# A change to a kernel

A Trainium2 kernel in raw Bass. Each change is traced through the code before it is run; then its result is given, and at the end why.

## The inputs

From the reference program:

~~~python
kernel_name = 'mk_macaron_d4_jaxref_r8_6fdff7'
~~~

The reference program's inputs, by name, type and shape:

~~~text
L0_attn_inputs: float32 [16, 256, 128]
L0_attn_key_param_tokens: float32 [512, 128]
L0_attn_value_param_tokens: float32 [512, 128]
L0_ffn_router_w: float32 [8, 128]
L0_ffn_w1: float32 [8, 256, 128]
L0_ffn_b1: float32 [8, 256]
L0_ffn_w2: float32 [8, 128, 256]
L0_ffn_b2: float32 [8, 128]
L1_attn_Wq: float32 [128, 128]
L1_attn_bq: float32 [128]
L1_attn_Wk: float32 [128, 128]
L1_attn_bk: float32 [128]
L1_attn_Wv: float32 [128, 128]
L1_attn_bv: float32 [128]
L1_attn_Wo: float32 [128, 128]
L1_attn_bo: float32 [128]
L1_ffn_Wr: float32 [128, 2]
L1_ffn_br: float32 [2]
L1_ffn_Wg: float32 [128, 8]
L1_ffn_bg: float32 [8]
L1_ffn_W1: float32 [8, 128, 512]
L1_ffn_b1: float32 [8, 512]
L1_ffn_W2: float32 [8, 512, 128]
L1_ffn_b2: float32 [8, 128]
L1_ffn_D1: float32 [128, 512]
L1_ffn_d1b: float32 [512]
L1_ffn_D2: float32 [512, 128]
L1_ffn_d2b: float32 [128]
L2_attn_Wq: float32 [128, 128]
L2_attn_Wk: float32 [128, 128]
L2_attn_Wv: float32 [128, 128]
L2_attn_Wo: float32 [128, 128]
L2_ffn_router_weight: float32 [16, 128]
L2_ffn_router_bias: float32 [16]
L2_ffn_w_gate: float32 [16, 64, 128]
L2_ffn_w_up: float32 [16, 64, 128]
L2_ffn_w_down: float32 [16, 128, 64]
L3_attn_Wq: float32 [128, 128]
L3_attn_Wk: float32 [128, 128]
L3_attn_Wv: float32 [128, 128]
L3_ffn_W1: float32 [512, 128]
L3_ffn_b1: float32 [512]
L3_ffn_W2: float32 [128, 512]
L3_ffn_b2: float32 [128]
~~~

## The kernel

This version passes the check below. Parts that the changes do not touch are left out, as marked.

~~~python
from contextlib import ExitStack
import numpy as np
import concourse.bass as bass
from concourse import mybir
F32 = mybir.dt.float32
F32R = mybir.dt.float32r
U32 = mybir.dt.uint32
BF16 = mybir.dt.bfloat16
ALU = mybir.AluOpType
ACT = mybir.ActivationFunctionType
AX = mybir.AxisListType
P = 128
D = 128
B, T = 16, 256
TOK = B * T
CH = 512
NT = CH // P
NC = TOK // CH
# ... lines 19 to 25 left out
FF0 = dict(kind="ffn", name="ff0", n=16, ne=8, act=ACT.Gelu, route="softmax", coef=0.5)
PAT = dict(kind="pattention", name="pat", n=4, ne=1, act=ACT.Gelu, route=None, coef=1.0)
FF1 = dict(kind="ffn", name="ff1", n=36, ne=9, act=ACT.Relu, route="softmax_dense", coef=0.5)
AT1 = dict(kind="attention", name="at1", n=0, ne=0, act=None, route=None, coef=1.0, heads=16, per=2)
GLU = dict(kind="glu", name="glu", n=8, ne=8, act=ACT.Silu, route="grouped", coef=0.5)
AT2 = dict(kind="attention", name="at2", n=0, ne=0, act=None, route=None, coef=1.0, heads=1, per=1)
FF3 = dict(kind="ffn", name="ff3", n=4, ne=1, act=ACT.Gelu, route=None, coef=0.5)
RET = dict(kind="retention", name="ret", n=0, ne=0, act=None, route=None, coef=1.0)
LAYERS = [FF0, PAT, FF0, FF1, AT1, FF1, GLU, AT2, GLU, FF3, RET, FF3]
def columns(parts):
    at, out = 0, {}
# ... lines 37 to 48 left out
B_PIECE = WB_N // (3 * NC)
A_PIECE = WA_N // NC
assert B_PIECE * 3 * NC == WB_N and A_PIECE * NC == WA_N
C_COLS, C_N = columns([("ident", P), ("iota", 16), ("bias2", 16), ("b1_0", 16), ("b2_0", 8),
                       ("b1_1", 36), ("b2_1", 9), ("b1_3", 4), ("b2_3", 1), ("rb0", 1), ("rb1", 1), ("rb2", 1),
# ... lines 54 to 61 left out
GAIN_LAG, SCALE_LAG = 2, 2
# ... lines 63 to 72 left out
def twelve_sublayers(nc, x_in, w0, ws, wb, wa, w3, cst, sel, x_out, layers=LAYERS):
    NL = len(layers)
    with ExitStack() as ctx:
# ... lines 76 to 99 left out
        gain = sb("gain", [P, 2, CH])
        scaled = sb("scaled", [P, 2, CH])
        yT = sb("yT", [P, CH])
# ... lines 103 to 137 left out
        def const(name, rows=P, lo=0, hi=None):
            a, w = C_COLS[name]
            return consts[0:rows, a + lo:a + (w if hi is None else hi)]
        ident = const("ident")
        bank = [ctx.enter_context(nc.psum_tensor(f"bank{i}", [P, CH], F32)) for i in range(8)]
        h_bank = [bank[0], bank[1], bank[4]]
        y_bank = [bank[2], bank[3]]
# ... lines 145 to 153 left out
        x_stored = sem("x_stored")
        const_ready = sem("const_ready")
        stats_done, mean_done, eps_added, rstd_done = sem("stats_done"), sem("mean_done"), sem("eps_added"), sem("rstd_done")
        z_done, zT_done, zhi_done, zlo_done = sem("z_done"), sem("zT_done"), sem("zhi_done"), sem("zlo_done")
# ... lines 158 to 161 left out
        gain_mm, gain_done = sem("gain_mm"), sem("gain_done")
        y_done, scaled_done = sem("y_done"), sem("scaled_done")
        added = sem("added")
        yT_done, turned, x_done = sem("yT_done"), sem("turned"), sem("x_done")
# ... lines 166 to 180 left out
        def wait(eng, s, value):
            if isinstance(value, int) and value <= 0:
                return
            eng.wait_ge(s, value)
        def before(L, f):
            return sum(f(layers[i]) for i in range(L)) * NC
        TILES = [before(L, lambda y: y["n"] if y["kind"] in ("ffn",) else 0) for L in range(NL + 1)]
        ROUTED = [before(L, lambda y: 1 if y["route"] else 0) for L in range(NL + 1)]
        EXPERTS = [before(L, lambda y: y["ne"] if y["kind"] in ("ffn",) else 0) for L in range(NL + 1)]
        GAINS = [before(L, lambda y: y["ne"] if y["route"] else 0) for L in range(NL + 1)]
        ADDS = [before(L, lambda y: y["ne"] - 1 if y["kind"] == "ffn" and y["route"] else 0) for L in range(NL + 1)]
        PAIRS = [before(L, lambda y: y["n"] if y["kind"] == "glu" else 0) for L in range(NL + 1)]
        GLUS = [before(L, lambda y: 1 if y["kind"] == "glu" else 0) for L in range(NL + 1)]
        PATS = [before(L, lambda y: 1 if y["kind"] == "pattention" else 0) for L in range(NL + 1)]
        ATTS = [before(L, lambda y: 1 if y["kind"] == "attention" else 0) for L in range(NL + 1)]
        GROUPS = [before(L, lambda y: SEQ * y["heads"] // y["per"] if y["kind"] == "attention" else 0) for L in range(NL + 1)]
        RSTEPS = [before(L, lambda y: R_STEPS[y["route"]] if y["route"] else 0) for L in range(NL + 1)]
        class Job:
            def __init__(self, L, c, u, pair=0):
                self.L, self.c, self.u, self.pair, self.y = L, c, u, pair, layers[L]
                self.J = L * NC + c
# ... lines 202 to 205 left out
                self.experts = EXPERTS[L] + c * ne
                self.gains = GAINS[L] + c * ne
                self.adds = ADDS[L] + c * (ne - 1)
                self.rsteps = RSTEPS[L] + c * R_STEPS.get(self.y["route"], 0)
        def job_first(job):
            return isinstance(job.c, int) and job.c == 0
        def job_is_last(job):
            return job.L == NL - 1 and isinstance(job.c, int) and job.c == NC - 1
# ... lines 214 to 217 left out
        def turn(job, e):
            return (e + (job.u if job.y["ne"] % 2 else 0)) % 2
# ... lines 220 to 229 left out
        def tail(job, after, lag):
            return 0 if after is not None and joined(after) else lag
        YT = [before(L, lambda y: 0 if y["kind"] == "ffn" and y["route"] else 1) for L in range(NL + 1)]
        def each_job(eng, main):
            for L in range(NL):
                def pair(c0, number):
                    for u in range(2):
# ... lines 237 to 240 left out
                        elif isinstance(c0, int) and c0 == 0:
                            prev = Job(L - 1, NC - 1, 1) if L else None
                        else:
                            prev = Job(L, c0 - 1, 1)
                        if prev is not None and prev.y["kind"] == "retention":
                            prev = None
                        if isinstance(c, int) and c == NC - 1:
                            after = Job(L + 1, 0, 0) if L + 1 < NL else None
# ... lines 249 to 252 left out
                with eng.Fori(1, NC // 2 - 1) as i:
                    pair(i * 2, i)
                pair(NC - 2, NC // 2 - 1)
        def hook_names(after):
            names = list(HOOKS) if after is not None else ["fin"]
            return names if after is None or after.y["route"] else names[:5]
# ... lines 259 to 263 left out
        def retention_hooks(job, after):
            names = hook_names(after)
            return (names[:4], names[4:]) if after is not None and after.L == job.L else ([], names)
# ... lines 267 to 272 left out
        def hooks_at(job, after, places):
# ... lines 274 to 277 left out
            elif job.y["route"]:
                at = {**places, **LAST_AT[n]}
            else:
                at = DENSE_PE_AT if places is PE_AT else DENSE_TILE_AT
            return [[h for h in names if at.get(h) == k] for k in range(n)]
        def weights(job, part, k):
            name = job.y["name"]
            if name == "ff0":
                a = W0_COLS[f"{part}_{k // 2}"][0] + (k % 2) * P
                return w0_hi[:, a:a + P], w0_lo[:, a:a + P]
            if name == "ff3":
                a = (0 if part == "w1" else 512) + k * P
                return w3_hi[:, a:a + P], w3_lo[:, a:a + P]
            if name == "ff1":
# ... lines 292 to 294 left out
        def small(name, lo=0, hi=None):
            a, w = WS_COLS[name]
            s = slice(a + lo, a + (w if hi is None else hi))
            return ws_hi[:, s], ws_lo[:, s]
        def late(name, lo=0, hi=None):
            a, w = WA_COLS[name]
            s = slice(a + lo, a + (w if hi is None else hi))
            return wa_hi[:, s], wa_lo[:, s]
        def router(job):
            return {"ff0": lambda: small("router0"), "ff1": lambda: small("router1"),
                    "glu": lambda: late("router2")}[job.y["name"]]()
        def pat_rows(t):
            return hidden[:, t, :] if t < 3 else gain[:, 0, :]
        def pat_out(after):
            return bank[7] if after is not None and joined(after) else bank[0]
# ... lines 310 to 314 left out
            return (values1, turned_p1) if job.y["heads"] > 1 else (values2, turned_p2)
        block = ctx.enter_context(nc.Block())
        @block.sync
        def _(sp):
            xv = x[:, :].rearrange("p (t d) -> p t d", d=D)
            xd = x_in.rearrange("b (t p) d -> p (b t) d", p=P)
            od = x_out.rearrange("b (t p) d -> p (b t) d", p=P)
            sp.dma_start(xv[:, 0:NT, :], xd[:, 0:NT, :]).then_inc(first_in, 16)
            sp.dma_start(consts[:, :], cst).then_inc(consts_in, 16)
            sp.dma_start(hidden[0:32, :, :].rearrange("p a n -> p (a n)")[:, 0:9 * P], sel).then_inc(sel_in, 16)
            for i, (src, at, n) in enumerate(FIRST):
                if i >= 2:
                    sp.wait_ge(first_piece_split, i - 1)
                sp.dma_start(stage[:, i % 2, 0:n], {"ws": ws, "w0": w0}[src][:, at:at + n]).then_inc(first_piece_in[i % 2], 16)
                if i == 1:
                    sp.dma_start(xv[:, NT:, :], xd[:, NT:, :]).then_inc(rest_in, 16)
            if NL > 3:
                sp.wait_ge(first_piece_split, len(FIRST))
                for n in range(2):
                    sp.dma_start(stage[:, n, 0:B_PIECE], wb[:, n * B_PIECE:(n + 1) * B_PIECE]).then_inc(piece_in[n], 16)
                with sp.Fori(1, 3 * NC // 2) as i:
                    for u in range(2):
                        sp.wait_ge(piece_split, i * 2 + (u - 1))
                        sp.dma_start(stage[:, u, 0:B_PIECE],
                                     wb[:, bass.ds(i * (2 * B_PIECE) + u * B_PIECE, B_PIECE)]).then_inc(piece_in[u], 16)
            if NL > 6:
                for n in range(NC):
                    sp.wait_ge(piece_split, 3 * NC + n - 1)
                    sp.dma_start(stage[:, n % 2, 0:A_PIECE], wa[:, n * A_PIECE:(n + 1) * A_PIECE]).then_inc(piece_in[n % 2], 16)
# ... lines 344 to 352 stand in the diff
            nc.gpsimd.memset(eps[:, :], LN_EPS)
            nc.gpsimd.memset(per_key[:, :], 1.0 / 512)
            nc.gpsimd.memset(ones[:, :], 1.0)
            nc.gpsimd.memset(cw[:, :, :], 0.0)
            nc.gpsimd.memset(lgT[:, :], 0.0)
            nc.gpsimd.memset(groups[:, :, :], LOWEST).then_inc(const_ready, 1)
            pool.wait_ge(const_ready, 1)
            def rstd_of(job):
                pool.wait_ge(mean_done, job.J + 1)
                nc.gpsimd.tensor_tensor(var_eps[:, :], mean_var[:, :, 1], eps[:, :], ALU.add).then_inc(eps_added, 1)
                pool.wait_ge(eps_added, job.J + 1)
                wait(pool, z_done, job.J)
                nc.gpsimd.tensor_tensor(rstd[:, :], var_eps[:, :], minus_half[:, :], ALU.pow).then_inc(rstd_done, 1)
            def split_piece(number, slot, of_slot, hi, lo, n):
                w = stage[:, slot, 0:n]
                pool.wait_ge(piece_in[slot], of_slot * 16)
                nc.gpsimd.tensor_copy(hi, w).then_inc(piece_hi, 1)
                pool.wait_ge(piece_hi, number + 1)
                nc.gpsimd.tensor_tensor(lo, w, hi.bitcast(F32), ALU.subtract).then_inc(piece_split, 1)
            def weights_ahead(job):
                if job.L < 3 and NL > 3:
                    at = bass.ds(job.J * B_PIECE, B_PIECE)
                    split_piece(job.J, job.u, (job.L * NC // 2) + job.pair + 1, wb_hi[:, at], wb_lo[:, at], B_PIECE)
                if job.L == 5 and NL > 6:
                    at = bass.ds(job.c * A_PIECE, A_PIECE)
                    split_piece(job.c + 3 * NC, job.u, (3 * NC // 2) + job.pair + 1, wa_hi[:, at], wa_lo[:, at], A_PIECE)
            def add_expert(job, e):
                pool.wait_ge(scaled_done, job.gains + e + 1)
                if e == 1:
                    wait(pool, turned, job.J)
                    a = scaled[:, turn(job, 0), :]
                else:
                    pool.wait_ge(added, job.adds + e - 1)
                    a = yT[:, :]
                nc.gpsimd.tensor_tensor(yT[:, :], a, scaled[:, turn(job, e), :], ALU.add).then_inc(added, 1)
            def main(job, prev, after):
                y = job.y
                if y["kind"] == "ffn":
                    per = y["n"] // y["ne"]
                    hooks = hooks_at(job, after, TILE_AT)
                    for k in range(y["n"] + tail(job, after, SCALE_LAG)):
                        of, tile = behind(job, prev, k, SCALE_LAG)
                        if y["route"] and of is not None and tile % per == per - 1 and tile >= per:
                            add_expert(of, tile // per)
# ... lines 397 to 400 left out
                elif y["kind"] == "pattention":
                    pool.wait_ge(pa_squares, (PATS[job.L] + job.c) * NT + NT)
                    nc.gpsimd.tensor_tensor(norm[:, :], norm[:, :], per_key[:, :], ALU.mult).then_inc(pa_mean, 1)
                    pool.wait_ge(pa_mean, PATS[job.L] + job.c + 1)
                    nc.gpsimd.tensor_tensor(norm[:, :], norm[:, :], minus_half[:, :], ALU.pow).then_inc(pa_norm, 1)
                    if after is not None:
# ... lines 407 to 410 left out
                elif y["kind"] == "retention":
                    if after is not None:
                        rstd_of(after)
                elif y["kind"] == "glu":
                    n0 = PAIRS[job.L] + job.c * y["n"]
                    hooks = hooks_at(job, after, None)
                    for k in range(y["n"]):
                        pool.wait_ge(glu_uv, n0 + k + 1)
                        pool.wait_ge(gain_done, job.gains + k + 1)
                        wait(pool, glu_lo, n0 + (k - 2 if k >= 3 else (-1, 0, -2)[k]))
                        nc.gpsimd.tensor_tensor(hidden[:, k % 3, :], scaled[:, k % 2, :], gain[:, k % 2, :], ALU.mult).then_inc(glu_h, 1)
                        if k >= 1 and "stats" in hooks[k - 1]:
                            rstd_of(after)
            def keys_of_heads(job, after):
# ... lines 425 to 428 left out
                if y["heads"] > 1 and isinstance(job.c, int) and job.c == 0:
                    pool.wait_ge(x_done, job.L * NC - 1)
                    nc.gpsimd.memset(values1[:, :, :], 0.0).then_inc(zeroed, 1)
                for g in range(groups):
                    if y["heads"] > 1:
# ... lines 434 to 437 left out
                        pool_k = scaled[:, 1, b * T:(b + 1) * T].rearrange("p (o t) -> p o t", o=1).broadcast_to([P, 2, T])
                        hm = const("hmask", P, 2 * hp, 2 * hp + 2).rearrange("p (h o) -> p h o", o=1).broadcast_to([P, 2, T])
                        nc.gpsimd.tensor_tensor(gain[:, g % 2, :].rearrange("p (h t) -> p h t", h=2), pool_k, hm,
                                                ALU.mult).then_inc(at_keys, 1)
# ... lines 442 to 446 left out
        def _(act):
            def hook(h, after):
                if h == "zsplit":
                    act.wait_ge(zT_done, after.J + 1)
                    nc.scalar.activation(z_hi[:, after.u, :], turn_bank[:, :], ACT.Copy).then_inc(zhi_done, 1)
                elif h == "logitsT":
                    act.wait_ge(logits_done, after.R + 1)
                    bias = {"ff0": "rb0", "ff1": "rb1", "glu": "rb2"}[after.y["name"]]
                    nc.scalar.activation(lgT[0:32, :], route_bank[0:32, :], ACT.Identity,
                                         bias=const(bias, 32)).then_inc(lgT_done, 1)
                elif h == "rx":
                    route = after.y["route"]
                    w = R_WIDTH[route]
                    act.wait_ge(route_step, after.rsteps + R_BEFORE_EXP[route])
                    src = lg if route == "grouped" else masked
                    nc.scalar.activation(ex[:, :, 0:w], src[:, :, 0:w],
                                         ACT.Sigmoid if route == "grouped" else ACT.Exp).then_inc(exp_done, 1)
                elif h == "cT":
                    act.wait_ge(csT_done, after.R + 1)
                    nc.scalar.activation(cT[:, after.u, :], route_bank[0:32, :], ACT.Copy).then_inc(cT_done, 1)
            def tile(job, k):
                y = job.y
                act.wait_ge(up_done, job.tiles + k + 1)
                wait(act, lo_done, tile_before(job, k))
                m = slot(job, k)
                bias = const({"ff0": "b1_0", "ff1": "b1_1", "ff3": "b1_3"}[y["name"]], P, k, k + 1)
                nc.scalar.activation(hidden[:, m, :], h_bank[m][:, :], y["act"], bias=bias).then_inc(act_done, 1)
                if k % 2 == 0:
                    act.wait_ge(act_done, job.tiles + k + 1)
                    nc.scalar.activation(h_hi[:, m, :], hidden[:, m, :], ACT.Copy).then_inc(hi_by_act, 1)
            def first_piece(i):
                src, at, n = FIRST[i]
# ... lines 479 to 484 stand in the diff
                nc.scalar.activation(gain[:, turn(job, e), :], gain_bank[:, :], ACT.Copy).then_inc(gain_done, 1)
            def main(job, prev, after):
                y = job.y
                if y["kind"] == "ffn":
                    per = y["n"] // y["ne"]
                    hooks = hooks_at(job, after, TILE_AT)
                    for k in range(y["n"] + tail(job, after, GAIN_LAG)):
                        if k < y["n"]:
                            tile(job, k)
# ... lines 494 to 499 stand in the diff
                            if job.L == 0 and job_first(job) and k in PIECE_AFTER_TILE:
                                first_piece(PIECE_AFTER_TILE[k])
                elif y["kind"] == "pattention":
                    n0 = PATS[job.L] + job.c
                    hooks = spread(hook_names(after), 6)
                    for h in hooks[0]:
                        hook(h, after)
                    def squares(n0):
                        for t in range(NT):
                            act.wait_ge(pa_logits, n0 * NT + t + 1)
                            if t == 0:
                                wait(act, pa_norm, n0)
                                wait(act, pa_turned, n0 * NT)
                                wait(act, pa_gelu, n0 * NT)
                            nc.scalar.activation(pat_rows(t), bank[t][:, :], ACT.Square,
                                                 accum_out=norm[:, t:t + 1]).then_inc(pa_squares, 1)
                    if not joined(job):
                        squares(n0)
                    for h in hooks[1]:
                        hook(h, after)
                    act.wait_ge(pa_norm, n0 + 1)
                    for t in range(NT):
                        nc.scalar.activation(pat_rows(t), bank[t][:, :], ACT.Gelu, scale=norm[:, t:t + 1]).then_inc(pa_gelu, 1)
                    for k in range(4):
                        act.wait_ge(pa_turned, n0 * NT + k + 1)
                        nc.scalar.activation(h_hi[:, k % 3, :], bank[4 + k % 2][:, :], ACT.Copy).then_inc(pa_hi, 1)
                        for h in hooks[2 + k]:
                            hook(h, after)
                    if after is not None and joined(after):
                        squares(n0 + 1)
                elif y["kind"] == "attention":
                    if y["heads"] == 1 and isinstance(job.c, int) and job.c == 0:
                        for m in range(2):
                            act.wait_ge(piece_in[m], 16 * (3 * NC // 2 + NC // 2 + 1))
# ... lines 534 to 536 left out
                elif y["kind"] == "retention":
                    if job_first(job):
                        act.wait_ge(yT_done, YT[job.L])
                    act.wait_ge(rt_proj, job.c * 3 + 1)
                    wait(act, rt_kv, job.c)
                    nc.scalar.activation(gain[:, 0, :], bank[0][:, :], ACT.Copy).then_inc(rt_keys, 1)
# ... lines 543 to 549 left out
                elif y["kind"] == "glu":
                    n0 = PAIRS[job.L] + job.c * y["n"]
                    hooks = hooks_at(job, after, None)
                    for k in range(y["n"]):
                        act.wait_ge(glu_mm, n0 + k + 1)
                        wait(act, glu_h, n0 + k - 1)
                        nc.scalar.activation(scaled[:, k % 2, :], glu_bank(0, k)[:, :], ACT.Silu).then_inc(silu_done, 1)
                        if k == 0 and joined(job):
                            glu_split(n0 - y["n"], y["n"] - 1)
                        act.wait_ge(gain_mm, job.gains + k + 1)
                        nc.scalar.activation(gain[:, k % 2, :], gain_bank[:, :], ACT.Copy).then_inc(gain_done, 1)
# ... lines 561 to 569 left out
            def attention(job, after):
# ... lines 571 to 579 left out
                def queries_keys(job):
                    for i, name in enumerate(("bq", "bk")):
                        act.wait_ge(at_proj, (ATTS[job.L] + job.c) * 3 + i + 1)
                        if heads > 1:
                            nc.scalar.activation(scaled[:, i, :], bank[i][:, :], ACT.Identity, bias=const(name)).then_inc(at_qk, 1)
                        else:
                            nc.scalar.activation(scaled[:, i, :], bank[i][:, :], ACT.Copy).then_inc(at_qk, 1)
# ... lines 587 to 592 left out
                for g in range(groups):
# ... lines 594 to 598 left out
                    for qb in range(2):
                        for h in range(per):
# ... lines 601 to 603 left out
                            ins = nc.scalar.activation(probs[:, g % 2, at:at + keys], src, ACT.Exp,
                                                       bias=neg_max[:, g % 2, qb * per + h:qb * per + h + 1], scale=scale,
# ... lines 606 to 612 left out
                if after is not None and joined(after):
                    queries_keys(after)
                act.wait_ge(at_pv, G + groups)
                wait(act, turned, job.J)
                nc.scalar.activation(yT[:, :], bank[7][:, :], ACT.Copy).then_inc(at_raw, 1)
# ... lines 618 to 630 left out
        def _(dve):
            routing = []
            def hook(h, prev, after):
                if h == "fin" and prev is not None:
                    dve.wait_ge(turned, prev.J + 1)
                    at = bass.ds(prev.c * CH, CH)
                    nc.vector.scalar_tensor_tensor(out=x[:, at], in0=turn_bank[:, :], scalar=prev.y["coef"],
                                                   in1=x[:, at], op0=ALU.mult, op1=ALU.add).then_inc(x_done, 1)
                elif h == "stats":
                    if after.L:
                        wait(dve, x_done, after.J - NC + 1)
# ... lines 642 to 645 left out
                    wait(dve, mean_done, after.J)
# ... lines 647 to 649 left out
                    dve.wait_ge(stats_done, after.J + 1)
                    wait(dve, z_done, after.J)
# ... lines 652 to 655 left out
                elif h == "z":
                    dve.wait_ge(rstd_done, after.J + 1)
                    wait(dve, zT_done, after.J)
                    for t in range(NT):
                        ins = nc.vector.tensor_scalar(z_tok[:, t, :], x[:, bass.ds(after.c * CH + t * D, D)],
                                                      mean_var[:, t, 0:1], rstd[:, t:t + 1], ALU.subtract, ALU.mult)
                    ins.then_inc(z_done, 1)
                elif h == "zsplit":
                    dve.wait_ge(zhi_done, after.J + 1)
# ... lines 665 to 673 left out
                elif h == "r2d":
                    assert next(routing[-1], None) is None
# ... lines 676 to 686 left out
            def route_first(job):
                kind = job.y["route"]
# ... lines 689 to 702 left out
            def chosen(step, values, w, out, k):
# ... lines 704 to 708 left out
                iota = const("iota", P, 0, w)
# ... lines 710 to 713 left out
                step(nc.vector.tensor_reduce(out, hit[:, :, 0:w, 0:k], AX.X, ALU.add))
            def route_second(job):
                kind = job.y["route"]
# ... lines 717 to 719 left out
                if kind == "grouped":
                    step(nc.vector.tensor_tensor(lg[:, :, :], ex[:, :, :],
                                                 const("bias2").rearrange("p (o e) -> p o e", o=1).broadcast_to([P, NT, 16]), ALU.add))
                    v = lg[:, :, :].rearrange("p t (g m) -> p (t g) m", g=4)
                    s6 = pair6[:, :, :, :].rearrange("p t g m -> p (t g) m")
                    nc.vector.tensor_tensor(s6[:, :, 0:3], v[:, :, 0:3], v[:, :, 1:4], ALU.add)
                    nc.vector.tensor_tensor(s6[:, :, 3:5], v[:, :, 0:2], v[:, :, 2:4], ALU.add)
                    step(nc.vector.tensor_tensor(s6[:, :, 5:6], v[:, :, 0:1], v[:, :, 3:4], ALU.add))
# ... lines 728 to 735 left out
                    nc.vector.tensor_scalar(gfill[:, :, :], gmask[:, :, :], 1.0, -NEG, ALU.subtract, ALU.mult)
                    step(nc.vector.tensor_tensor(masked[:, :, :].rearrange("p t (g m) -> p (t g) m", g=4), v, g4, ALU.mult))
                    f4 = gfill[:, :, :].rearrange("p t (g o) -> p (t g) o", o=1).broadcast_to([P, NT * 4, 4])
                    mv = masked[:, :, :].rearrange("p t (g m) -> p (t g) m", g=4)
                    step(nc.vector.tensor_tensor(mv, mv, f4, ALU.add))
# ... lines 741 to 749 left out
                step(nc.vector.tensor_tensor(mask[:, :, 0:w], mask[:, :, 0:w], ex[:, :, 0:w], ALU.mult))
                if kind == "softmax_dense":
                    nc.vector.tensor_reduce(r_sum[:, :, 1:2], ex[:, :, 8:10], AX.X, ALU.add)
                step(nc.vector.tensor_reduce(r_sum[:, :, 0:1], mask[:, :, 0:w], AX.X, ALU.add))
                if kind == "grouped":
                    step(nc.vector.tensor_scalar(r_sum[:, :, 0:1], r_sum[:, :, 0:1], 1e-20, None, ALU.add))
# ... lines 756 to 759 left out
                if kind == "softmax_dense":
                    nc.vector.tensor_tensor(mask[:, :, 8:10], ex[:, :, 8:10], over(r_sum[:, :, 1:2], 2), ALU.mult)
                    step(nc.vector.tensor_tensor(mask[:, :, 0:8], mask[:, :, 0:8], over(r_sum[:, :, 0:1], 8), ALU.mult))
                    nc.vector.tensor_copy(cw[:, :, 8:9], mask[:, :, 9:10])
                    step(nc.vector.tensor_tensor(cw[:, :, 0:8], mask[:, :, 0:8], over(mask[:, :, 8:9], 8), ALU.mult))
                else:
                    scale = 2.5 if kind == "grouped" else 1.0
                    step(nc.vector.scalar_tensor_tensor(out=cw[:, :, 0:w], in0=mask[:, :, 0:w], scalar=scale,
                                                        in1=over(r_sum[:, :, 0:1], w), op0=ALU.mult, op1=ALU.mult))
                yield
                step(nc.vector.tensor_copy(cs_r[:, :, :], cw[:, :, :]))
                wait(dve, csT_done, job.R)
                nc.vector.tensor_copy(cs[:, :, 0:16], cs_r[:, :, :].bitcast(F32))
                step(nc.vector.tensor_tensor(cs[:, :, 16:32], cw[:, :, :], cs_r[:, :, :].bitcast(F32), ALU.subtract))
                assert count[0] == R_STEPS[kind], (kind, count[0])
            def tile(job, k):
                m = slot(job, k)
                if k % 2 == 0:
                    dve.wait_ge(hi_by_act, job.half_tiles + k // 2 + 1)
                else:
                    dve.wait_ge(act_done, job.tiles + k + 1)
                    nc.vector.tensor_copy(h_hi[:, m, :], hidden[:, m, :]).then_inc(hi_by_dve, 1)
                    dve.wait_ge(hi_by_dve, job.half_tiles + k // 2 + 1)
                nc.vector.tensor_tensor(h_lo[:, m, :], hidden[:, m, :], h_hi[:, m, :].bitcast(F32),
                                        ALU.subtract).then_inc(lo_done, 1)
            def first_piece(i):
                src, at, n = FIRST[i]
                hi, lo = {"ws": (ws_hi, ws_lo), "w0": (w0_hi, w0_lo)}[src]
                dve.wait_ge(first_piece_hi, i + 1)
                nc.vector.tensor_tensor(lo[:, at:at + n], stage[:, i % 2, 0:n], hi[:, at:at + n].bitcast(F32),
                                        ALU.subtract).then_inc(first_piece_split, 1)
# ... lines 791 to 806 stand in the diff
                    per = y["n"] // y["ne"]
                    hooks = hooks_at(job, after, TILE_AT)
                    for k in range(y["n"] + tail(job, after, SCALE_LAG)):
# ... lines 810 to 816 stand in the diff
                                hook(h, prev, after)
                            if job.L == 0 and job_first(job) and k in PIECE_AFTER_TILE:
                                first_piece(PIECE_AFTER_TILE[k])
                elif y["kind"] == "pattention":
                    n0 = PATS[job.L] + job.c
                    hooks = spread(hook_names(after), 6)
                    for i in range(2):
                        for h in hooks[i]:
                            hook(h, prev, after)
                    for k in range(4):
                        dve.wait_ge(pa_hi, n0 * NT + k + 1)
                        nc.vector.tensor_tensor(h_lo[:, k % 3, :], bank[4 + k % 2][:, :], h_hi[:, k % 3, :].bitcast(F32),
                                                ALU.subtract).then_inc(pa_lo, 1)
                        for h in hooks[2 + k]:
                            hook(h, prev, after)
                    dve.wait_ge(pa_y, n0 + 1)
                    wait(dve, turned, job.J)
                    nc.vector.tensor_copy(yT[:, :], pat_out(after)[:, :]).then_inc(yT_done, 1)
                elif y["kind"] == "attention":
                    if y["heads"] == 1 and isinstance(job.c, int) and job.c == 0:
                        ternary_weights()
                    attention(job, prev, after)
                elif y["kind"] == "retention":
                    retention(job, prev, after)
                elif y["kind"] == "glu":
                    n0 = PAIRS[job.L] + job.c * y["n"]
                    hooks = hooks_at(job, after, None)
                    for k in range(y["n"]):
                        dve.wait_ge(silu_done, n0 + k + 1)
                        nc.vector.tensor_tensor(scaled[:, k % 2, :], scaled[:, k % 2, :], glu_bank(1, k)[:, :],
                                                ALU.mult).then_inc(glu_uv, 1)
# ... lines 848 to 858 left out
            def glu_out(job):
                dve.wait_ge(glu_y, GLUS[job.L] + job.c + 1)
                wait(dve, turned, job.J)
                nc.vector.tensor_copy(yT[:, :], bank[4][:, :]).then_inc(yT_done, 1)
# ... lines 863 to 866 left out
            def ternary_weights():
# ... lines 868 to 873 left out
                step(nc.vector.tensor_scalar(w_size[:, 2:4], bank[7][:, 0:2], 1.0 / (4 * D * D), 1e-8, ALU.mult, ALU.max))
                nc.vector.tensor_scalar(w_size[:, 4:6], w_size[:, 2:4], 0.5, None, ALU.mult)
                step(nc.vector.tensor_scalar(w_size[:, 6:8], w_size[:, 2:4], -0.5, None, ALU.mult))
                for m in range(2):
# ... lines 878 to 885 left out
                    step(nc.vector.tensor_tensor(used, above, w, ALU.add))
# ... lines 887 to 889 left out
            def retention(job, prev, after):
# ... lines 891 to 904 left out
                nc.vector.tensor_tensor(scaled[:, 0, :], bank[3][:, :], gain[:, 0, :], ALU.mult).then_inc(rt_kv, 1)
                dve.wait_ge(rt_kv, c + 1)
                for b in range(SEQ):
                    nc.vector.tensor_tensor(moments[:, 0, :], moments[:, 0, :], scaled[:, 0, b * T:(b + 1) * T],
                                            ALU.add).then_inc(rt_moment, 1)
                    dve.wait_ge(rt_moment, c * 2 + b + 2)
                if isinstance(c, int) and c == NC - 1:
# ... lines 912 to 914 left out
            def retention_end(job):
                nc.vector.tensor_tensor_scan(states[:, 1:T], decay[:, 1:T], moments[:, 0, 1:T], 0.0,
                                             ALU.mult, ALU.add).then_inc(rt_scan, 1)
# ... lines 918 to 922 left out
                dve.wait_ge(rt_queries, NC)
                with dve.Fori(0, NC) as c:
                    J = job.L * NC + c
                    at = bass.ds(c * CH, CH)
                    dve.wait_ge(turned, J)
                    nc.vector.tensor_tensor(yT[:, :].rearrange("p (b t) -> p b t", b=SEQ),
                                            queries[:, at].rearrange("p (b t) -> p b t", b=SEQ),
                                            states_t[:, :].rearrange("p (o t) -> p o t", o=1).broadcast_to([P, SEQ, T]),
                                            ALU.mult).then_inc(yT_done, 1)
                    dve.wait_ge(turned, J + 1)
                    nc.vector.tensor_tensor(x[:, at], turn_bank[:, :], x[:, at], ALU.add).then_inc(x_done, 1)
            def attention(job, prev, after):
# ... lines 935 to 944 left out
                def values_out(job):
                    dve.wait_ge(at_proj, (ATTS[job.L] + job.c) * 3 + 3)
                    for t in range(NT):
                        src = bank[2][:, t * P:(t + 1) * P]
                        if heads > 1:
                            out = values[:, t, :].rearrange("p (h s) -> p h s", h=HEADS)[:, :, 0:HD]
                            ins = nc.vector.tensor_tensor(out, src.rearrange("p (h s) -> p h s", h=HEADS),
                                                          const("bv").rearrange("p (h s) -> p h s", h=HEADS), ALU.add)
# ... lines 953 to 961 left out
                for g in range(groups):
# ... lines 963 to 972 left out
                    nc.vector.tensor_scalar(neg_max[:, g % 2, 0:2 * per], row_max[:, g % 2, 0:2 * per], -scale, None,
                                            ALU.mult).then_inc(at_negmax, 1)
# ... lines 975 to 983 left out
                for t in range(NT):
                    ins = nc.vector.tensor_tensor(normalised()[:, t * P:(t + 1) * P].rearrange("p (h s) -> p h s", h=heads),
                                                  bank[4][:, t * P:(t + 1) * P].rearrange("p (h s) -> p h s", h=heads),
                                                  inv_sum[:, t, 0:heads].rearrange("p (h o) -> p h o", o=1).broadcast_to([P, heads, D // heads]),
                                                  ALU.mult)
                ins.then_inc(at_norm, 1)
                if after is not None and joined(after):
# ... lines 991 to 994 left out
                if heads > 1:
                    nc.vector.tensor_scalar(yT[:, :], bank[7][:, :], const("bo"), None, ALU.add).then_inc(yT_done, 1)
                else:
                    nc.vector.tensor_copy(yT[:, :], bank[7][:, :]).then_inc(yT_done, 1)
                for h in late_hooks:
                    hook(h, prev, after)
            dve.wait_ge(const_ready, 1)
            dve.wait_ge(consts_in, 16)
            dve.wait_ge(sel_in, 16)
            nc.vector.tensor_copy(sel1[:, :, :].rearrange("p e m -> p (e m)"),
                                  hidden[0:32, :, :].rearrange("p a n -> p (a n)")[:, 0:9 * P]).then_inc(sel_ready, 1)
            nc.vector.tensor_copy(ident_b[:, :], ident)
            nc.vector.tensor_copy(cmask_b[:, :], const("cmask"))
            nc.vector.tensor_copy(ones_r[:, :], ones[:, :]).then_inc(setup_done, 1)
            first = Job(0, 0, 0)
            for h in START:
                if isinstance(h, int):
                    first_piece(h)
                else:
                    hook(h, None, first)
            each_job(dve, main)
            last = Job(NL - 1, NC - 1, 1)
            hook("fin", last, None)
        @block.tensor
        def _(pe):
            def product(out, w, z, start, stop):
                (w_hi, w_lo), (a_hi, a_lo) = w, z
                nc.tensor.matmul(out, w_hi, a_hi, start=start, stop=False)
                nc.tensor.matmul(out, w_hi, a_lo, start=False, stop=False)
                return nc.tensor.matmul(out, w_lo, a_hi, start=False, stop=stop)
            def hook(h, prev, after):
                if h == "fin" and prev is not None:
                    if prev.y["kind"] == "ffn" and prev.y["route"]:
                        pe.wait_ge(added, prev.adds + prev.y["ne"] - 1)
                    else:
                        pe.wait_ge(yT_done, YT[prev.L] + prev.c + 1)
                    pe.wait_ge(zlo_done, prev.J + (3 if after is not None else 1 if job_is_last(prev) else 2))
                    for t in range(NT):
                        ins = nc.tensor.transpose(turn_bank[:, t * P:(t + 1) * P], yT[:, t * P:(t + 1) * P], ident)
                    ins.then_inc(turned, 1)
                elif h == "zT":
                    pe.wait_ge(z_done, after.J + 1)
                    if after.y["kind"] == "retention" and not job_first(after):
                        pe.wait_ge(x_done, after.L * NC - (isinstance(after.c, int) and after.c == 1))
                    else:
                        wait(pe, x_done, after.J - 2)
                    for t in range(NT):
                        ins = nc.tensor.transpose(turn_bank[:, t * P:(t + 1) * P], z_tok[:, t, :], ident)
                    ins.then_inc(zT_done, 1)
                elif h == "logits":
                    pe.wait_ge(zlo_done, after.J + 1)
                    wait(pe, cT_done, after.R)
                    product(route_bank[:, :], router(after), z_of(after), True, True).then_inc(logits_done, 1)
                elif h == "back":
                    pe.wait_ge(const_ready, 1)
                    pe.wait_ge(lgT_done, after.R + 1)
                    for t in range(NT):
                        ins = nc.tensor.transpose(route_bank[:, t * P:(t + 1) * P], lgT[:, t * P:(t + 1) * P], ident)
                    ins.then_inc(back_done, 1)
                elif h == "cs":
                    pe.wait_ge(route_step, after.rsteps + R_STEPS[after.y["route"]])
                    for t in range(NT):
                        ins = nc.tensor.transpose(route_bank[0:32, t * P:(t + 1) * P], cs[:, t, :], ident)
                    ins.then_inc(csT_done, 1)
            def z_of(job):
                return z_hi[:, job.u, :], z_lo[:, job.u, :]
            def up(job, k):
                first_piece(job, k)
                wait(pe, act_done, tile_before(job, k))
# ... lines 1064 to 1067 left out
            def gain_bc(job, e):
                wait(pe, gain_done, job.gains + e)
                nc.tensor.matmul(gain_bank[:, :], sel1[:, e, :], cT[:, job.u, :], start=True, stop=True).then_inc(gain_mm, 1)
            def down(job, k):
# ... lines 1072 to 1074 left out
                if k % per == 0:
                    if job.y["route"]:
                        wait(pe, scaled_done, job.gains + e - 1)
                    else:
                        wait(pe, yT_done, YT[job.L] + job.c - 1)
                ins = product(y_bank[turn(job, e)][:, :], weights(job, "w2", k), (h_hi[:, slot(job, k), :], h_lo[:, slot(job, k), :]),
                              k % per == 0, k % per == per - 1)
                if k % per == per - 1:
                    ins.then_inc(y_done, 1)
            def main(job, prev, after):
                y = job.y
                pe.wait_ge(zlo_done, job.J + 1)
                if y["kind"] == "ffn":
# ... lines 1088 to 1091 left out
                    if y["name"] == "ff3" and job_first(job):
# ... lines 1093 to 1098 left out
                    if y["route"]:
                        pe.wait_ge(cT_done, job.R + 1)
                    for k in range(y["n"]):
                        if y["route"] and k % per == 0:
# ... lines 1103 to 1106 left out
                        elif after is not None and joined(after):
                            if not y["route"]:
# ... lines 1109 to 1113 left out
                            for m in tiles[k + 3 - y["n"]]:
                                if m == 0:
                                    pe.wait_ge(zlo_done, after.J + 1)
# ... lines 1117 to 1131 left out
            def retention(job, prev, after):
# ... lines 1133 to 1145 left out
                if isinstance(c, int) and c == NC - 1:
# ... lines 1147 to 1150 left out
                    pe.wait_ge(zlo_done, job.J + 1)
                    with pe.Fori(0, NC) as i:
                        pe.wait_ge(yT_done, i + (YT[job.L] + 1))
                        pe.wait_ge(x_done, i + job.L * NC)
                        for t in range(NT):
                            ins = nc.tensor.transpose(turn_bank[:, t * P:(t + 1) * P], yT[:, t * P:(t + 1) * P], ident)
                        ins.then_inc(turned, 1)
                for h in at_end:
                    hook(h, prev, after)
            def quiet(job):
                if isinstance(job.c, int) and job.c == 0:
                    before_ = layers[job.L - 1]
                    if before_["kind"] == "ffn" and before_["route"]:
                        pe.wait_ge(scaled_done, GAINS[job.L])
                        pe.wait_ge(added, ADDS[job.L])
                    else:
                        wait(pe, yT_done, YT[job.L])
            def z_tile(job, t):
                return z_hi[:, job.u, t * P:(t + 1) * P], z_lo[:, job.u, t * P:(t + 1) * P]
            def pattention(job, prev, after):
# ... lines 1171 to 1175 left out
                wait(pe, yT_done, YT[job.L] + job.c)
# ... lines 1177 to 1204 left out
                if after is not None and joined(after):
                    pe.wait_ge(zlo_done, after.J + 1)
                    logits(after)
                down(3)
            def glu(job, prev, after):
# ... lines 1210 to 1218 left out
                def weigh(job, k):
                    wait(pe, gain_done, job.gains + k)
# ... lines 1221 to 1227 left out
                for k in range(n):
# ... lines 1229 to 1232 left out
                    if k == 0:
                        wait(pe, yT_done, YT[job.L] + job.c)
# ... lines 1235 to 1239 left out
                    if k + 2 >= n and after is not None and joined(after):
                        if k + 2 == n:
                            pe.wait_ge(zlo_done, after.J + 1)
# ... lines 1243 to 1247 left out
            def attention(job, prev, after):
# ... lines 1249 to 1257 left out
                def queries_keys(job):
                    pe.wait_ge(zlo_done, job.J + 1)
# ... lines 1260 to 1265 left out
                def scores(job, g):
# ... lines 1267 to 1269 left out
                    if heads > 1:
                        pe.wait_ge(at_keys, G - GROUPS[job.L] + g + 1)
                        keys = gain[:, g % 2, :].rearrange("p (h t) -> p h t", h=per)
                    else:
                        keys = scaled[:, 1, b * T:(b + 1) * T].rearrange("p (h t) -> p h t", h=1)
# ... lines 1275 to 1279 left out
                    for qb in range(2):
                        out = bank[2 * (g % 2) + qb][:, 0:per * (qb + 1) * P].rearrange("p (h k) -> p h k", h=per)
                        q = scaled[:, 0, b * T + qb * P:b * T + (qb + 1) * P]
# ... lines 1283 to 1287 left out
                def turn(g):
                    pe.wait_ge(at_probs, G + g + 1)
                    wait(pe, at_out_a, G + g)
                    wait(pe, at_out_d, G + g)
                    probs = hidden[:, :, :].rearrange("p a n -> p (a n)").rearrange("p (s n) -> p s n", s=2)[:, g % 2, :]
                    for h in range(per):
                        nc.tensor.transpose(bank[4][:, 2 * h * P:(2 * h + 1) * P], probs[:, h * P:(h + 1) * P], ident)
                        at = per * P + h * 2 * P
                        nc.tensor.transpose(bank[4][:, (2 * h + 1) * P:(2 * h + 2) * P], probs[:, at:at + P], ident)
                        ins = nc.tensor.transpose(bank[5][:, h * P:(h + 1) * P], probs[:, at + P:at + 2 * P], ident)
                    ins.then_inc(at_turned, 1)
                def weigh(g):
                    b, hp = g // (groups // SEQ), g % (groups // SEQ)
                    if g == 0:
                        wait(pe, yT_done, YT[job.L] + job.c)
# ... lines 1303 to 1322 left out
                for g in range(groups):
                    if g + 1 < groups and not (g == 0 and joined(job)):
                        scores(job, g + 1)
                    turn(g)
# ... lines 1327 to 1330 left out
                follow = after is not None and joined(after)
# ... lines 1332 to 1337 left out
                for t in range(NT):
                    ins = nc.tensor.transpose(bank[4][:, t * P:(t + 1) * P], yT[:, t * P:(t + 1) * P], ident)
# ... lines 1340 to 1350 left out
                if late_hooks:
                    pe.wait_ge(yT_done, YT[job.L] + job.c + 1)
# ... lines 1353 to 1364 left out
            hook("fin", Job(NL - 1, NC - 1, 1), None)
# ... lines 1366 to 1375 left out
def lay_out(i):
# ... lines 1377 to 1408 left out
    cst["b2_0"][:] = i["L0_ffn_b2"].T
    cst["b1_1"][:, 0:32] = i["L1_ffn_b1"].reshape(-1, P).T
    cst["b1_1"][:, 32:36] = i["L1_ffn_d1b"].reshape(-1, P).T
    cst["b2_1"][:, 0:8] = i["L1_ffn_b2"].T
    cst["b2_1"][:, 8] = i["L1_ffn_d2b"]
    cst["b1_3"][:] = i["L3_ffn_b1"].reshape(-1, P).T
    cst["b2_3"][:, 0] = i["L3_ffn_b2"]
# ... lines 1416 to 1428 left out
~~~

## The check

Each version is built for the chip and then run in the instruction-level simulator with its race detector on. The run must end, and the outputs must be finite and agree with the reference within bounds. A version can fail by a data race, a semaphore race, a deadlock, NaN or inf, wrong values, a read of memory that it has not written, or a refusal by the build. The simulator fills memory that was never written with NaN and refuses most reads of bytes that still belong to an earlier tile.

## Change 1, to the kernel above

~~~diff
--- before.py
+++ after.py
@@ -344,9 +344,12 @@
                 for n in range(2):
                     sp.wait_ge(piece_split, 4 * NC + n - 1)
                     sp.dma_start(stage[:, n, 0:512], w3[:, n * 512:(n + 1) * 512]).then_inc(piece_in[n], 16)
+            early = (NC - 2) * NT
+            sp.wait_ge(x_done, NL * NC - 2)
+            sp.dma_start(od[:, 0:early, :], xv[:, 0:early, :]).then_inc(x_stored, 16)
             sp.wait_ge(x_done, NL * NC)
-            sp.dma_start(od, xv).then_inc(x_stored, 16)
-            sp.wait_ge(x_stored, 16)
+            sp.dma_start(od[:, early:, :], xv[:, early:, :]).then_inc(x_stored, 16)
+            sp.wait_ge(x_stored, 32)
         @block.gpsimd
         def _(pool):
             nc.gpsimd.memset(minus_half[:, :], -0.5)
@@ -479,6 +482,10 @@
                 act.wait_ge(first_piece_in[i % 2], 16 * (i // 2 + 1))
                 nc.scalar.activation({"ws": ws_hi, "w0": w0_hi}[src][:, at:at + n], stage[:, i % 2, 0:n],
                                      ACT.Copy).then_inc(first_piece_hi, 1)
+            def dense_out(job):
+                act.wait_ge(y_done, job.experts + 1)
+                wait(act, turned, job.J)
+                nc.scalar.activation(yT[:, :], y_bank[turn(job, 0)][:, :], ACT.Identity, bias=const("b2_3", P)).then_inc(yT_done, 1)
             def gain_of(job, e):
                 act.wait_ge(gain_mm, job.gains + e + 1)
                 wait(act, scaled_done, job.gains + e - 1)
@@ -494,6 +501,8 @@
                         of, at = behind(job, prev, k, GAIN_LAG)
                         if y["route"] and of is not None and at % per == 0:
                             gain_of(of, at // per)
+                        if not y["route"] and of is not None and at == y["n"] - 1:
+                            dense_out(of)
                         if k < y["n"]:
                             for h in hooks[k]:
                                 hook(h, after)
@@ -791,16 +800,12 @@
             def scale_expert(job, e):
                 y = job.y
                 dve.wait_ge(y_done, job.experts + e + 1)
-                b2 = const({"ff0": "b2_0", "ff1": "b2_1", "ff3": "b2_3"}[y["name"]], P, e, e + 1)
-                if y["route"]:
-                    dve.wait_ge(gain_done, job.gains + e + 1)
-                    wait(dve, added, job.adds + (e - 1 if e < 2 else max(e - 2, 1)))
-                    m = turn(job, e)
-                    nc.vector.scalar_tensor_tensor(out=scaled[:, m, :], in0=y_bank[m][:, :], scalar=b2,
-                                                   in1=gain[:, m, :], op0=ALU.add, op1=ALU.mult).then_inc(scaled_done, 1)
-                else:
-                    wait(dve, turned, job.J)
-                    nc.vector.tensor_scalar(yT[:, :], y_bank[turn(job, e)][:, :], b2, None, ALU.add).then_inc(yT_done, 1)
+                b2 = const({"ff0": "b2_0", "ff1": "b2_1"}[y["name"]], P, e, e + 1)
+                dve.wait_ge(gain_done, job.gains + e + 1)
+                wait(dve, added, job.adds + (e - 1 if e < 2 else max(e - 2, 1)))
+                m = turn(job, e)
+                nc.vector.scalar_tensor_tensor(out=scaled[:, m, :], in0=y_bank[m][:, :], scalar=b2,
+                                               in1=gain[:, m, :], op0=ALU.add, op1=ALU.mult).then_inc(scaled_done, 1)
             def main(job, prev, after):
                 y = job.y
                 if y["kind"] == "ffn":
@@ -810,7 +815,7 @@
                         if k < y["n"]:
                             tile(job, k)
                         of, at = behind(job, prev, k, SCALE_LAG)
-                        if of is not None and at % per == per - 1:
+                        if y["route"] and of is not None and at % per == per - 1:
                             scale_expert(of, at // per)
                         if k < y["n"]:
                             for h in hooks[k]:
~~~

### Trace

1. The hunks, in order.
 - Hunk 1 (sync): the single store of `x` becomes two. One covers tiles 0 to `early`, gated by `x_done >= NL*NC-2`; the other covers the rest, gated by `NL*NC`. The final `x_stored` wait becomes 32.
 - Hunk 2 (ScalarE): new `dense_out`. It waits `y_done` and `turned`, reads `y_bank[turn(job,0)]` (bank 2 or 3) and `b2_3`, writes `yT`, and increments `yT_done`.
 - Hunk 3 (ScalarE main): calls it for non-routed ffn when `at == n-1`.
 - Hunk 4 (VectorE `scale_expert`): the dense branch goes.
 - Hunk 5 (VectorE main): the call is gated by `y["route"]`.

2. Early store bounds. TOK = 4096, CH = 512, so NC = 8, NT = 4 and NL = 12. `early` = 24 tiles of D = 128 columns, which is columns 0 to 3071, chunks 0 to 5. `x_done` is incremented only on VectorE, once per job and in job order: by `fin`, and by the retention loop for layer 10. The wait is for 94, so jobs 0 to 93 have finished. Job 93 is layer 11, chunk 5 (88+5). Do later writes touch those columns? The remaining ones are `fin` of job 94 at 3072 to 3583 and of job 95 at 3584 to 4095. They are disjoint from the DMA's source, and `stats` and `z` only read `x`. The second store waits for 96 and covers tiles 24 to 31. Together the two cover the output once.

3. Is the slice `od[:, 0:early, :]` a legal view? `od` uses the same rearrange as `xd`, and `xd[:, 0:NT, :]` is already sliced that way. The (b t) merge has a uniform step, since T = 2*128. Dim 0 on the SBUF side is the 128 partitions.

4. `x_stored` with two DMAs in flight. The Trainium skill's DMA page warns that a shared semaphore's intermediate value can be filled by the other DMA. The only printed wait is 32, the whole total of both, so it cannot pass with either unfinished.

5. `dense_out` operands. ScalarE may read PSUM and write SBUF. The bias `const("b2_3", P)` has rows=P and width 1 from `("b2_3", 1)`, so it is [128,1]. It lies in `consts`, from the same DMA as the `b1_*` columns that ScalarE's `tile` already reads in earlier layers. The output and bank are both fp32 [128,512]. Identity computes y + b2, the same value as the removed `tensor_scalar`. Only ff3 is an unrouted ffn, so the fixed name fits, and `b2` for ff0/ff1 stays in the VectorE dictionary.

6. Does every ff3 job get exactly one call? n = 4, per = 4, and both lags are 2. VectorE formerly fired at `at % 4 == 3`, i.e. `at == 3`. ScalarE fires at `at == 3` from `behind(job, prev, k, GAIN_LAG)` with the same lag value. Its body is left out, but the two loops call it with equal arguments. A joined job is served at k = 1 of its successor. The last of a layer is served at k = 5 of the tail, since `tail` gives 2 when `after` is None or not joined. The `y["route"]` test uses the current job, while `of` is of the same layer, as the existing `gain_of` guard also assumes. Old and new conditions select the same events.

7. Bank reuse. PE writes bank 2+u for chunk c after `wait(pe, yT_done, YT[L]+c-1)`. At c = 2 this is YT+1, meaning chunk 0's read is complete, and it used the same bank. That increment now comes from the ScalarE instruction that read the bank, so it covers the right reader. `y_done >= experts+1` orders the read after `down(3)`. Job c+1 writes the other bank, so no engine shares a bank with the ScalarE read. The next layer, retention, rewrites low banks; `quiet` waits `yT_done` at YT[L] for an unrouted predecessor.

8. `yT` contents. Could ScalarE overwrite `yT` before it was transposed? `wait(act, turned, job.J)` requires J earlier jobs turned. For layer 9, chunk 0, J = 72 and GLU's last job (71) must be turned; that transpose itself waited for VectorE's `yT_done`. For layer 11, J = 88 includes the eight turns of the retention loop. In the other direction, retention's VectorE write waits `turned >= J`, starting at 80, after job 79 was turned.

9. `yT_done` now has two incrementing engines. Can one job's increment meet a wait meant for another? ScalarE's increment for job J follows `turned >= J`, and each turn of a job that raises `yT_done` followed a `yT_done` wait for its own job. So all VectorE increments for layer 8 come before any from layer 9. Retention's VectorE increments follow `turned >= 80`, hence ScalarE's layer 9 ones; layer 11 follows `turned >= 88`. The increments are totally ordered, and the semaphore race closes on those waits.

10. Deadlock by the new place on ScalarE. In job J, after `tile(job,1)`, ScalarE blocks for `y_done` of J-1, from PE's `down(3)`. No up of the successor is issued before that `down`. `down(3)` also needs `lo_done` of tile 3 from VectorE, which depends on ScalarE work already issued. No ring there.

11. Hooks. PE's `fin(J-1)` waits `yT_done` for J-1 and `zlo_done >= J-1+3`, i.e. the split of job J+1's z. ScalarE reaches `dense_out(J-1)` at k = 1 before `hooks[1]`. Does `zsplit(J+1)` need `fin(J-1)`? `zT` waits only `x_done >= (J+1)-2`, which is `fin` up to J-2, done in job J-1. `dense_out(J-1)` needs `turned >= J-1`, again `fin` up to J-2. VectorE had the same blocking point at the same k with the same hook lists, and ScalarE's hooks wait on nothing that follows `dense_out` there.

12. The end. In job 95, `dense_out(94)` at k = 1 needs `turned >= 94`, from PE during job 94. The tail's `dense_out(95)` at k = 5 needs 95, which is `fin(94)`; that waits `yT_done` for 94 and `zlo_done >= 96`, both available. The final `fin(95)` waits `yT_done` for 95 and `zlo_done >= 96`, since `job_is_last` gives +1. Then `x_done` reaches 96 and the second store goes.

13. Did anything lean on VectorE's program order for the removed write? `fin` on VectorE waits `turned >= prev.J+1` explicitly. ScalarE's retention start waits `yT_done >= YT[L]`, which its own tail has issued by then. Retention's PE body is mostly left out, but the printed waits name the semaphore rather than the engine.

14. Weighing. No fault was found in the store split, operands, bank reuse or ordering. The riskiest access is ScalarE's write of `yT` with a `yT_done` now raised from two engines; `wait(act, turned, job.J)` closes it. The residual risk is in the omitted bodies of `behind` and `joined`. The forecast is a pass.

Verdict before the run: it passes the check (chance of passing: 89 in 100).

### Result

The version failed with a data race.

~~~text
PsumBankConflict: PSUM bank conflict (core 0): PE WRITE(bank6) and the earlier DVE READ(bank6) both use PSUM bank 6, partitions 0-31, and nothing orders them: the earlier instruction is DVE instruction #5877 and engine PE is only synchronized with DVE instructions through #5876.
Prior Instruction I-20299 : DVE TensorScalarPtr wait:S[turned]>=95 out=[dt.float32@x_set+3072:[[4096, 128], [1, 512]]] in=[dt.float32@bank6_set:[[512, 128], [1, 512]], 0.5, dt.float32@x_set+3072:[[4096, 128], [1, 512]]] op0=AluOpType.mult reverse0=False op1=AluOpType.add reverse1=False apply_transpose=False is_tensor_scalar_addr=False is_scalar_tensor_tensor=True is_tensor_tensor_scan=False negate_second_output=False  update:S[x_done]++1
Current Instruction I-33602 :  PE Matmult wait:S[zlo_done]>=96 out=[dt.float32@bank6_set:[[512, 128], [1, 128]]] in=[dt.float32@consts_set:[[512, 128], [1, 128]], dt.float32@yT_set:[[512, 128], [1, 128]]] start_tensor_calc=True stop_tensor_calc=True is_transpose=True tile_size=(128, 128) tile_position=(0, 0) 
~~~

## Trying a fix

The message says that VectorE's `fin` of job 94 (wait `turned` >= 95, `x` at column 3072, increments `x_done`) reads bank6, `turn_bank`, and PE's transpose of `yT` behind `zlo_done` >= 96 overwrites it unordered. That is the closing `hook("fin", Job(NL - 1, NC - 1, 1), None)`, job 95. The split counted by 96 is job 95's own, made before VectorE's `fin(94)`. In the old code `yT_done` for job 95 came from VectorE's tail, after `fin(94)` in program order. Change 1 raises it from `dense_out` on ScalarE, which waits only for `turned` >= 95, and the bank's reader waits for that same value. PE must now wait for the reader itself: `x_done` >= `prev.J`. Job 94's `fin`, with `after` None too, has the same lost order towards `fin(93)`. Earlier ones wait for the split of job `prev.J + 2`, which follows that read. One wait mends both.

~~~diff
--- before.py
+++ after.py
@@ -1035,4 +1035,6 @@
                         pe.wait_ge(yT_done, YT[prev.L] + prev.c + 1)
                     pe.wait_ge(zlo_done, prev.J + (3 if after is not None else 1 if job_is_last(prev) else 2))
+                    if after is None:
+                        pe.wait_ge(x_done, prev.J)
                     for t in range(NT):
                         ins = nc.tensor.transpose(turn_bank[:, t * P:(t + 1) * P], yT[:, t * P:(t + 1) * P], ident)
~~~

For jobs 94 and 95 the wait asks for `x_done` 94 and 95, so VectorE's `fin(93)` and `fin(94)` have finished reading bank 6 before PE writes it. Neither read needs the transpose that it holds back: they need `turned` 94 and 95, raised before. The old `yT_done` path implied the same order, so a ring is unlikely. What remains is another order once carried by VectorE's `yT_done` in a left-out body. Chance of passing: 88 in 100.

The patched version passed the check.

The run confirms the cure for job 95's transposes; the patched version was not run on a chip. That `dense_out` "waits only for `turned` >= 95" is too short: it waits for `y_done` too, but by the message PE's waits together still do not reach VectorE's `fin(94)`. For job 94, "has the same lost order towards `fin(93)`" is not borne out: that call's transposes come earlier and the failing run reported none of them. What orders them likely stands in left-out lines, so there the guard is probably more than needed. Change 1 stays whole; PE gives up only starting those transposes before VectorE's preceding `fin` ends. No run tested the wait on `fin(94)` alone.

## Why change 1 failed

The Trainium skill's PSUM page decides the case: TensorE writing and VectorE reading one bank and quadrant together raises `PSUM_COLLISION`, with wrong data for the reader. Until the change, VectorE's own program order put the read ahead of the increment that PE awaited. A chip lacks the order too, so harm is possible there; whether timing brings the two together is not run.

The trace in hindsight. Step 13 asked the right question, "Did anything lean on VectorE's program order for the removed write?", but tested only VectorE's and ScalarE's waits, then took it as enough that other waits "name the semaphore rather than the engine". Which engine raises the semaphore was the point. Step 12 called the two waits of `fin(94)` "both available" and then only listed those of `fin(95)`: that tests for deadlock, not for order against VectorE's read of `turn_bank`. Step 8 followed `yT` in both directions and never bank 6.

The printed waits show most of the gap: PE's last `zT`, for job 95, waits only for `x_done` 93, and `dense_out` names no `x_done` at all. That no other wait of PE reaches the read rests on hook placement and PE bodies left out of the print; there the message settles it. Step 14 ranked `yT` as the riskiest access and let `wait(act, turned, job.J)` close it; that closes `yT` only. Its "No fault was found in the store split, operands, bank reuse or ordering" was therefore wrong about bank 6, and the fault did not lie in the bodies of `behind` and `joined`, where it put the residual risk. The passing run of the patched version shows no second fault.

To carry over. When a semaphore's increment moves to another engine, take each wait on it and list the earlier reads and writes of the old engine that it ordered by program order, PSUM banks included. Check the last iteration apart, where the other waits no longer advance.
